# A change to a kernel

A Trainium2 kernel in raw Bass. Each change is traced through the code before it is run; then its result is given, and at the end why.

## The inputs

From the reference program:

~~~python
kernel_name = 'mk_seq_postln_d1_jaxref_r4_f4245a'
_drawn_inputs = setup_inputs
def setup_inputs(seed: int=0):
    np.random.seed(seed)
    _w = jnp.asarray
    def _L0_attn_setup():
        import jax, jax.numpy as jnp
        import numpy as np
        HIDDEN = 1024
        NUM_HEADS = 32
        HEAD_DIM = HIDDEN // NUM_HEADS
        B, S = (2, 256)
        def _alibi_slopes(n):
            start = 2.0 ** (-2.0 ** (-(np.log2(n) - 3)))
            return np.array([start ** (i + 1) for i in range(n)], dtype=np.float32)
        key = jax.random.key(seed)
        k1, k2, k3, k4 = jax.random.split(key, 4)
        hidden_states = jax.random.normal(k1, (B, S, HIDDEN), jnp.float32)
        Wq = jax.random.normal(k2, (HIDDEN, HIDDEN), jnp.float32) * 0.02
        Wkv = jax.random.normal(k3, (HIDDEN, 2 * HEAD_DIM), jnp.float32) * 0.02
        Wo = jax.random.normal(k4, (HIDDEN, HIDDEN), jnp.float32) * 0.02
        return {'hidden_states': hidden_states, 'Wq': Wq, 'Wkv': Wkv, 'Wo': Wo}
    _L0_attn_in = _L0_attn_setup()
    def _L0_ffn_setup():
        import jax, jax.numpy as jnp
        import numpy as np
        RANKS = (8, 16, 32, 64)
        TOPK = 1
        SCALING = 1.0 / 4
        key = jax.random.key(seed)
        ks = jax.random.split(key, 7)
        D_IN, D_OUT, MAX_R, N_RANKS = (1024, 1024, 64, len(RANKS))
        B_, S_ = (4, 512)
        return {'hidden_states': jax.random.normal(ks[0], (B_, S_, D_IN), jnp.float32), 'W': jax.random.normal(ks[1], (D_OUT, D_IN), jnp.float32) * 0.02, 'b': jax.random.normal(ks[2], (D_OUT,), jnp.float32) * 0.02, 'A': jax.random.normal(ks[3], (MAX_R, D_IN), jnp.float32) * 0.02, 'B': jnp.zeros((D_OUT, MAX_R), jnp.float32) + jax.random.normal(ks[4], (D_OUT, MAX_R), jnp.float32) * 0.02, 'gate_w': jax.random.normal(ks[5], (N_RANKS, D_IN), jnp.float32) * 0.02, 'gate_b': jax.random.normal(ks[6], (N_RANKS,), jnp.float32) * 0.02}
    _L0_ffn_in = _L0_ffn_setup()
    _d = {'L0_attn_hidden_states': _L0_attn_in['hidden_states'], 'L0_attn_Wq': _L0_attn_in['Wq'], 'L0_attn_Wkv': _L0_attn_in['Wkv'], 'L0_attn_Wo': _L0_attn_in['Wo'], 'L0_ffn_W': _L0_ffn_in['W'], 'L0_ffn_b': _L0_ffn_in['b'], 'L0_ffn_A': _L0_ffn_in['A'], 'L0_ffn_B': _L0_ffn_in['B'], 'L0_ffn_gate_w': _L0_ffn_in['gate_w'], 'L0_ffn_gate_b': _L0_ffn_in['gate_b']}
    _x0 = _d['L0_attn_hidden_states']
    _d['L0_attn_hidden_states'] = jax.random.normal(jax.random.fold_in(jax.random.key(seed), 1), (2, 2048, 1024), dtype=_x0.dtype)
    del _x0
    return _d
def setup_inputs(seed=0):
    import zlib
    import numpy as np
    out = dict(_drawn_inputs(seed))
    spreads = {}
    factors = {'L0_ffn_b': 3.406, 'L0_ffn_gate_b': 23.337}
    for name, (base, spread) in spreads.items():
        noise = np.random.default_rng([zlib.crc32(name.encode()), seed]).standard_normal(out[name].shape)
        drawn = base * np.exp(spread * noise) if base else spread * noise
        out[name] = jnp.asarray(drawn.astype(out[name].dtype))
    for name, factor in factors.items():
        out[name] = (out[name] * factor).astype(out[name].dtype)
    return out
~~~

## The kernel

This version passes the check below. Parts that the changes do not touch are left out, as marked.

~~~python
from contextlib import ExitStack
import numpy as np
import concourse.bass as bass
from concourse import mybir
ALU = mybir.AluOpType
ACT = mybir.ActivationFunctionType
AX = mybir.AxisListType
F32 = mybir.dt.float32
F32R = mybir.dt.float32r
BF16 = mybir.dt.bfloat16
I32 = mybir.dt.int32
P = 128
B, T, D = 2, 2048, 1024
NH, DH = 32, 32
DC = D // P
GH = P // DH
HG = NH // GH
QB = 512
NSEG = T // QB
QT = QB // P
SCALE = DH ** -0.5
EPS = 1e-5
MASKED = -1.0e30
START = 1
PROBS = 6
KR = 3 * DH + 1
RANKS = (8, 16, 32, 64)
NRK = len(RANKS)
RM = max(RANKS)
WX = D + RM + NRK
WCH = WX // 3
NTT = B * T // P
DIST0 = NSEG * QT - QT
def alibi_slopes(n):
    start = 2.0 ** (-2.0 ** (-(np.log2(n) - 3)))
    return [float(np.float32(start ** (i + 1))) for i in range(n)]
def ktiles(s):
    return QT * (s + 1)
TILES_B = HG * GH * sum(ktiles(s) for s in range(NSEG))
STEPS_B = TILES_B // GH
def tiles_before(s, u):
    return HG * GH * sum(ktiles(x) for x in range(s)) + u * (GH * ktiles(s))
def steps_before(s, u):
    return HG * sum(ktiles(x) for x in range(s)) + u * ktiles(s)
def pairs_summed(s):
    return ktiles(s) // 2 - 1 if s else 0
PAIRS_B = HG * sum(pairs_summed(s) for s in range(NSEG))
def pairs_before(s, u):
    return HG * sum(pairs_summed(x) for x in range(s)) + u * pairs_summed(s)
def parity(s, u0, n=3):
    return (HG * s + u0) % n
def bank_of(count):
    return count % 3
def slot_of(count):
    return count % PROBS
def a_chunks(s):
    return [(h, t, c, QB if c < s else (t + 1) * P) for c in range(s + 1) for h in range(GH) for t in range(QT)]
Q_SPACE = 0.5
X_SPACE = (1, 1.5, 2.5, 2.5)
RECIP_AT = ((2, 4, 6, 8, 9), (5, 19, 28, 29, 30), (14, 26, 44, 45, 46), (20, 36, 60, 61, 62))
def plan_step(s, has_a, sa, has_q, prep, has_r):
    n = ktiles(s)
    slots = n * GH
    chunks = a_chunks(sa) if has_a else []
    a_slots = slots - (7 if s else 6)
    at = {}
    for i, x in enumerate(chunks):
        at.setdefault(i * a_slots // len(chunks), []).append(("A", x))
    if has_a:
        at.setdefault(a_slots, []).append(("CV", 0))
        at.setdefault(a_slots + 2, []).append(("CT", 0))
    space = X_SPACE[s]
    misc = [(space, ("X", j)) for j in range(DC)] + [(1, ("KV", 0)), (space, ("VT", 0))] if prep else []
    if has_q:
        misc += [(1 if s else Q_SPACE, ("Q", j)) for j in range(DC)]
        misc += [(min(s + 1, 3), ("QE", h)) for h in range(GH)]
    place = 1.0
    for width, x in misc:
        at.setdefault(min(a_slots - 1, int(place)), []).append(x)
        place += width
    if has_q:
        at.setdefault(min(a_slots - 1, int(place)) if s else slots - 1, []).append(("WS", 0))
    out = []
    recip_at = {x: part for part, x in enumerate(RECIP_AT[s])}
    summed = pairs_summed(s)
    for k in range(n):
        for h in range(GH):
            i = k * GH + h
            out += [x for x in at.get(i, []) if x[0] == "X"]
            out.append(("S", (k, h)))
            if has_r and i in recip_at:
                out.append(("R", recip_at[i]))
            out += [x for x in at.get(i, []) if x[0] != "X"]
            if k and h == 1:
                out.append(("PV", k - 1))
            if h == 3 and k > 2 * summed:
                out.append(("SM", k - 1))
            if h == 3 and k >= 4 and k % 2 == 0 and k // 2 - 2 < summed:
                out.append(("SP", k // 2 - 2))
        if k % 2 and k // 2 < summed:
            out.append(("ADD", k // 2))
    if summed:
        out.append(("SP", summed - 1))
    out += [("PV", n - 1), ("SM", n - 1)]
    out.append(("OE", 0))
    return out
def program(nc, x, wq, wkv, wo, w, bias, la, lb, gate_w, gate_b, out):
    nc.disable_value_cache = True
    slopes = alibi_slopes(NH)
    att = nc.dram_tensor("att_scratch", (B * NSEG * HG, QT, P, P), F32, kind="Internal").ap()
    slope_rows = nc.dram_tensor("slope_rows", (NH, QB), F32, kind="Internal").ap()
    xb = x.rearrange("b (s t p) d -> b s p t d", t=QT, p=P)
    xt = x.rearrange("b (i p) d -> (b i) p d", p=P)
    ot = out.rearrange("b (i p) d -> (b i) p d", p=P)
    wq_v = wq.rearrange("(c p) (g m) -> g p c m", p=P, m=P)
    wo_v = wo.rearrange("(c p) n -> c p n", p=P)
    w_v = w.rearrange("(o p) n -> o p n", p=P)
    with ExitStack() as ctx:
        def sem(name):
            return ctx.enter_context(nc.semaphore(name))
        def sb(c, name, shape, dt):
            return c.enter_context(nc.sbuf_tensor(name, shape, dt))
        def pb(c, name, shape, dt=F32):
            return c.enter_context(nc.psum_tensor(name, shape, dt))
        ident = sb(ctx, "ident", [P, P], F32)
        attention(nc, sb, pb, sem, slopes, xb, wq_v, wkv, att, slope_rows, ident)
        feed_forward(nc, sb, pb, sem, xt, ot, wo_v, w_v, bias, la, lb, gate_w, gate_b, att, ident)
def attention(nc, sb, pb, sem, slopes, xb, wq_v, wkv, att, slope_rows, ident):
    with ExitStack() as ctx:
        identb = sb(ctx, "identb", [P, P], BF16)
        maskb = sb(ctx, "maskb", [P, P], BF16)
        maskt = sb(ctx, "maskt", [P, P], BF16)
        ones = sb(ctx, "ones", [P, DH], F32)
        slope = sb(ctx, "slope", [P, NH], F32)
        slope4 = sb(ctx, "slope4", [P, NH, QT], F32)
        dist_i = sb(ctx, "dist_i", [P, DIST0 + QT], I32)
        dist = sb(ctx, "dist", [P, DIST0 + QT], F32)
        alibi = sb(ctx, "alibi", [P, NH, DIST0 + QT], F32)
        slope_row = sb(ctx, "slope_row", [NH, QB], F32R)
        kpos_i = sb(ctx, "kpos_i", [P, T], I32)
        xs = sb(ctx, "xs", [P, QT, D], F32)
        xh = sb(ctx, "xh", [P, DC, QB], F32R)
        xl = sb(ctx, "xl", [P, DC, QB], F32R)
        wkv_raw = sb(ctx, "wkv_raw", [P, DC, 2 * DH], F32)
        wkvh = sb(ctx, "wkvh", [P, DC, P], F32R)
        wkvl = sb(ctx, "wkvl", [P, DC, P], F32R)
        wq_raw = sb(ctx, "wq_raw", [P, DC, P], F32)
        wqh = sb(ctx, "wqh", [P, DC, P], F32R)
        wql = sb(ctx, "wql", [P, DC, P], F32R)
        kmax = sb(ctx, "kmax", [P, T], F32R)
        kexp = sb(ctx, "kexp", [P, T], F32R)
        vt_sb = sb(ctx, "vt_sb", [P, QB], F32)
        val = sb(ctx, "val", [P, T // P, DH], F32)
        qst = [sb(ctx, f"qst{i}", [P, GH, QB], F32R) for i in range(3)]
        mxp = sb(ctx, "mxp", [P, GH * QT, NSEG], F32)
        mx = sb(ctx, "mx", [P, GH * QT], F32)
        shift = sb(ctx, "shift", [P, GH * QT], F32)
        shift_t = sb(ctx, "shift_t", [GH * QT, P], F32R)
        prob = [sb(ctx, f"prob{i}", [P, GH, QB], F32) for i in range(PROBS)]
        o_sb = sb(ctx, "o_sb", [P, QB], F32)
        s_sb = sb(ctx, "s_sb", [P, QB], F32)
        r_sb = sb(ctx, "r_sb", [P, QB], F32)
        at_sb = sb(ctx, "at_sb", [P, QB], F32)
        ps_s = [pb(ctx, f"ps_s{i}", [P, QB]) for i in range(2)]
        ps_a = [pb(ctx, f"ps_a{i}", [P, QB]) for i in range(3)]
        ps_o = pb(ctx, "ps_o", [P, QB])
        ps_sum = pb(ctx, "ps_sum", [P, QB])
        ps_m = pb(ctx, "ps_m", [P, QB])
        def turned_in(s, j):
            return ps_m if s else ps_a[j % 2]
        counters = []
        def counter(name):
            counters.append(sem(name))
            return counters[-1]
        pool_c = sem("pool_c")
        vec_c = sem("vec_c")
        pe_c = sem("pe_c")
        rows_out = sem("rows_out")
        wkv_in = sem("wkv_in")
        went_on = sem("went_on")
        x_in = counter("x_in")
        wq_in = counter("wq_in")
        xt_ps = counter("xt_ps")
        xh_done = counter("xh_done")
        xl_done = counter("xl_done")
        kv_ps = counter("kv_ps")
        kv_hi = counter("kv_hi")
        kv_lo = counter("kv_lo")
        kv_done = counter("kv_done")
        vt_ps = counter("vt_ps")
        vt_done = counter("vt_done")
        wqh_done = counter("wqh_done")
        wql_done = counter("wql_done")
        q_ps = counter("q_ps")
        qh_done = counter("qh_done")
        ql_done = counter("ql_done")
        stack_in = counter("stack_in")
        c_max = counter("c_max")
        c_vec = counter("c_vec")
        c_ps = counter("c_ps")
        c_out = counter("c_out")
        c_in = counter("c_in")
        o_copied = counter("o_copied")
        r_done = counter("r_done")
        at_done = counter("at_done")
        at_out = counter("at_out")
        s_full = counter("s_full")
        e_done = counter("e_done")
        a_full = counter("a_full")
        a_done = counter("a_done")
        pv_done = counter("pv_done")
        pair_done = counter("pair_done")
        sm_done = counter("sm_done")
        VEC_C = 2 * NH + 3 + 2 * QT + 8
        UB = NSEG * HG
        def walk(eng, prologue, unit_step, epilogue):
            with eng.Fori(0, B) as b:
                prologue(b)
                for s in range(NSEG):
                    more = s + 1 < NSEG
                    if s == 0:
                        for u in range(HG - 2):
                            unit_step(b, s, u, u, plan_step(s, True, s, True, False, u > 0))
                    else:
                        with eng.Fori(0, 2) as i:
                            for j in range(3):
# ... lines 227 to 230 left out
        def ahead(s, u, d, const):
            return (s, u + d) if const + d < HG else (s + 1, const + d - HG)
        def unit_no(b, s, u):
            return b * UB + (HG * s) + u
        taken = []
        def counts(eng, b, s, u):
            taken.append(eng)
            values = (unit_no(b, s, u), START + b * TILES_B + tiles_before(s, u),
                      START + b * STEPS_B + steps_before(s, u))
            regs = [eng.alloc_register(f"{name}_{len(taken)}") for name in ("unit", "tiles", "steps")]
            for reg, value in zip(regs, values):
                eng.reg_mov(reg, value)
            return tuple(eng.snap(reg, min_val=low) for reg, low in zip(regs, (0, START, START)))
        with nc.Block() as start:
            @start.sync
            def _(sp):
                for c in counters:
                    sp.sem_inc(c, START)
        block = ctx.enter_context(nc.Block())
        @block.sync
        def _(sp):
# ... lines 252 to 255 left out
            def last_row(buf):
                return qst[buf][3 * DH:KR].bitcast(F32)
            def load_x(b, s, batch=None):
                sp.wait_ge(xt_ps, START + DC * (b * NSEG + s))
                sp.dma_start(xs[:], xb[b, s] if batch is None else xb[batch, 0]).then_inc(x_in, 16)
            def load_wq(number, u):
                sp.wait_ge(wql_done, START + number)
                sp.dma_start(wq_raw[:], wq_v[u]).then_inc(wq_in, 16)
            def put_slopes(b, s, u, buf, old_tiles):
                g = unit_no(b, s, u)
                sp.wait_ge(s_full, START + old_tiles)
                sp.wait_ge(stack_in, START + 32 * g)
                rows = slope_rows[bass.ds(u * GH, GH)].rearrange("(a h) t -> a h t", a=1)
                sp.dma_start(last_row(buf), rows).then_inc(stack_in, 16)
            def repeat_q(b, s, u, buf):
                g = unit_no(b, s, u)
                sp.wait_ge(ql_done, START + GH * (g + 1))
                sp.dma_start(qst[buf][DH:2 * DH].bitcast(F32), qst[buf][0:DH].bitcast(F32)).then_inc(stack_in, 16)
            def put_shift(b, s, u, buf):
                sp.wait_ge(c_out, START + unit_no(b, s, u) + 1)
                sp.dma_start(last_row(buf), shift_t[:].bitcast(F32)).then_inc(c_in, 16)
            def store_before(g):
                sp.wait_ge(at_done, START + g)
                sp.dma_start(att[g - 1].rearrange("t p q -> p t q"),
                             at_sb[:].rearrange("p (t q) -> p t q", t=QT)).then_inc(at_out, 16)
            def prologue(b):
                for u in range(2):
                    put_slopes(b, 0, u, u, b * TILES_B)
                    load_wq(b * UB + u + 1, u + 1)
                    repeat_q(b, 0, u, u)
                put_shift(b, 0, 0, 0)
            def step(b, s, u, const, plan):
                if ("QE", 0) in plan:
# ... lines 289 to 291 left out
                    load_wq(unit_no(b, s, u) + 3, (u + 3) % HG)
                if s == 0 and const == 0:
                    load_x(b, 1)
                if const == HG - 1 and s + 2 < NSEG:
                    load_x(b, s + 2)
                for what, arg in plan:
                    if what == "R" and arg == QT:
                        store_before(unit_no(b, s, u))
                    if what == "QE" and arg == GH - 1:
                        repeat_q(b, s2, u2, parity(s, const + 2))
                    if what == "CT":
                        s1, u1 = ahead(s, u, 1, const)
                        put_shift(b, s1, u1, parity(s, const + 1))
            def epilogue(b):
                load_x(b, NSEG, (b + 1) % B)
                store_before(b * UB + UB)
# ... lines 308 to 314 left out
        def _(pool):
# ... lines 316 to 331 left out
            def split_wq(number):
                pool.wait_ge(wqh_done, START + number + 1)
                nc.gpsimd.tensor_tensor(wql[:], wq_raw[:], wqh[:].bitcast(F32), ALU.subtract).then_inc(wql_done, 1)
            def prologue(b):
                for u in range(2):
                    split_wq(b * UB + u + 1)
            def step(b, s, u, const, plan):
                g, tiles, steps = counts(pool, b, s, u)
                for what, arg in plan:
                    if what == "WS":
                        split_wq(g + 3)
                    if what == "R" and arg == QT:
                        divide(g)
                    if what == "ADD":
                        k = 2 * arg
                        c1 = max(0, k + 1 - QT * s) * P
                        even, odd = (prob[slot_of(steps_before(s, const) + k + i)] for i in range(2))
                        pool.wait_ge(e_done, tiles + GH * (k + 2))
                        pool.wait_ge(pv_done, steps + (k + 1))
                        nc.gpsimd.tensor_tensor(even[:, :, c1:], even[:, :, c1:], odd[:, :, c1:],
                                                ALU.add).then_inc(pair_done, 1)
            def divide(g):
                pool.wait_ge(r_done, START + QT * g)
                pool.wait_ge(at_out, START + 16 * (g - 1))
                nc.gpsimd.tensor_tensor(at_sb[:], o_sb[:], r_sb[:], ALU.mult).then_inc(at_done, 1)
            split_wq(0)
            walk(pool, prologue, step, lambda b: divide(b * UB + UB))
        @block.scalar
        def _(act):
            def split_x(b, s, j):
                n = DC * (b * NSEG + s) + j
                act.wait_ge(xt_ps, START + n + 1)
                nc.scalar.activation(xh[:, j], turned_in(s, j)[:], ACT.Copy).then_inc(xh_done, 1)
            def split_wq(number):
                act.wait_ge(wq_in, START + 16 * (number + 1))
                act.wait_ge(q_ps, START + number)
                nc.scalar.activation(wqh[:], wq_raw[:], ACT.Copy).then_inc(wqh_done, 1)
            def take_q(number, buf, old_tiles, heads=range(GH)):
                for h in heads:
                    if h == 0:
                        act.wait_ge(q_ps, START + 1 + number)
                        act.wait_ge(s_full, old_tiles)
                    nc.scalar.activation(qst[buf][0:DH, h], ps_m[h * DH:(h + 1) * DH], ACT.Copy,
                                         scale=SCALE).then_inc(qh_done, 1)
            def prologue(b):
                for j in range(DC):
                    split_x(b, 0, j)
                for u in range(2):
                    take_q(b * UB + u, u, START + b * TILES_B)
                    split_wq(b * UB + u + 1)
            def step(b, s, u, const, plan):
                g, tiles, steps = counts(act, b, s, u)
                for what, arg in plan:
                    if what == "X":
                        split_x(b, s + 1, arg)
                    if what == "WS":
                        split_wq(g + 3)
                    if what == "QE":
                        take_q(g + 2, parity(s, const + 2), tiles, [arg])
                    if what == "S":
                        k, h = arg
                        c0 = max(0, k - QT * s) * P
                        slot = slot_of(steps_before(s, const) + k)
                        bank = h % 2
                        act.wait_ge(s_full, tiles + (GH * k + h + 1))
                        if h == 0:
                            early = s == 0 and steps_before(s, const) + k < PROBS
                            act.wait_ge(sm_done, steps + (-steps_before(s, const) if early else k + 1 - PROBS))
                        nc.scalar.activation(prob[slot][:, h, c0:], ps_s[bank][:, c0:], ACT.Exp,
                                             bias=alibi_of(u, h, k - QT * s)).then_inc(e_done, 1)
                    if what == "OE":
                        act.wait_ge(sm_done, steps + ktiles(s))
                        act.wait_ge(at_done, START + g)
                        nc.scalar.activation(o_sb[:], ps_o[:], ACT.Copy).then_inc(o_copied, 1)
                        nc.scalar.activation(s_sb[:], ps_sum[:], ACT.Copy).then_inc(o_copied, 1)
            def alibi_of(u, h, dist_tiles):
                return alibi_c[:, bass.ds((u * GH + h) * (DIST0 + QT) + DIST0 + dist_tiles, 1)]
            alibi_c = alibi[:].rearrange("p h j -> p (h j)")
            act.wait_ge(vec_c, VEC_C)
            split_wq(0)
            walk(act, prologue, step, lambda b: None)
        @block.vector
        def _(dve):
            for h in range(NH):
                nc.vector.memset(slope[:, h:h + 1], slopes[h]).then_inc(vec_c, 1)
            nc.vector.memset(kexp[3 * DH:KR].bitcast(F32), 1.0).then_inc(vec_c, 1)
            dve.wait_ge(pool_c, 7)
            nc.vector.tensor_copy(dist[:], dist_i[:]).then_inc(vec_c, 1)
            nc.vector.tensor_copy(kmax[3 * DH:KR], kpos_i[3 * DH:KR]).then_inc(vec_c, 1)
            dve.wait_ge(vec_c, NH + 3)
            slope4_c = slope4[:].rearrange("p h t -> p (h t)")
            for t in range(QT):
                nc.vector.tensor_copy(slope4[:, :, t], slope[:]).then_inc(vec_c, 1)
            for h in range(NH):
                nc.vector.tensor_scalar(alibi[:, h], dist[:], slopes[h], None, ALU.mult).then_inc(vec_c, 1)
            dve.wait_ge(pe_c, 1)
            for t in range(QT):
                nc.vector.tensor_copy(slope_row[:, t * P:(t + 1) * P], ps_m[0:NH, 0:P]).then_inc(vec_c, 1)
            dve.wait_ge(wkv_in, 16)
            for r in range(3):
                nc.vector.tensor_copy(wkvh[:, :, r * DH:(r + 1) * DH], wkv_raw[:, :, 0:DH]).then_inc(vec_c, 1)
            nc.vector.tensor_copy(wkvh[:, :, 3 * DH:P], wkv_raw[:, :, DH:2 * DH]).then_inc(vec_c, 1)
            dve.wait_ge(vec_c, 2 * NH + 3 + 2 * QT + 4)
            for r in range(3):
                cols = slice(r * DH, (r + 1) * DH)
                nc.vector.tensor_tensor(wkvl[:, :, cols], wkv_raw[:, :, 0:DH], wkvh[:, :, cols].bitcast(F32),
                                        ALU.subtract).then_inc(vec_c, 1)
            nc.vector.tensor_tensor(wkvl[:, :, 3 * DH:P], wkv_raw[:, :, DH:2 * DH],
                                    wkvh[:, :, 3 * DH:P].bitcast(F32), ALU.subtract).then_inc(vec_c, 1)
            def split_x(b, s, j):
                n = DC * (b * NSEG + s) + j
                dve.wait_ge(xh_done, START + n + 1)
                nc.vector.tensor_tensor(xl[:, j], turned_in(s, j)[:], xh[:, j].bitcast(F32), ALU.subtract).then_inc(xl_done, 1)
            def take_kv(b, s):
                sg = b * NSEG + s
                cols = slice(s * QB, (s + 1) * QB)
                dve.wait_ge(kv_ps, START + sg + 1)
                if s == 0:
# ... lines 450 to 457 left out
            def take_v(b, s):
                sg = b * NSEG + s
                dve.wait_ge(vt_ps, START + sg + 1)
                nc.vector.tensor_copy(val[:, s * QT:(s + 1) * QT], ps_m[:, 0:QT * DH].rearrange(
                    "p (t d) -> p t d", t=QT)).then_inc(vt_done, 1)
            def take_q(g, buf, heads=range(GH)):
                for h in heads:
                    dve.wait_ge(qh_done, GH * g + (START + h + 1))
                    nc.vector.scalar_tensor_tensor(qst[buf][2 * DH:3 * DH, h], ps_m[h * DH:(h + 1) * DH], SCALE,
                                                   qst[buf][0:DH, h].bitcast(F32), ALU.mult,
                                                   ALU.subtract).then_inc(ql_done, 1)
            def maximum(tiles, i, chunk, bank):
                h, t, c, cols = chunk
                dve.wait_ge(a_full, tiles + (i + 1))
                nc.vector.tensor_reduce(mxp[:, h * QT + t, c:c + 1], ps_a[bank][:, 0:cols], AX.X,
                                        ALU.max).then_inc(a_done, 1)
            def shifts(g, tiles, s, u):
                dve.wait_ge(a_done, tiles + GH * ktiles(s))
                nc.vector.tensor_reduce(mx[:], mxp[:, :, 0:s + 1], AX.X, ALU.max).then_inc(c_max, 1)
                dve.wait_ge(c_max, START + g + 1)
                nc.vector.scalar_tensor_tensor(shift[:], slope4_c[:, bass.ds(u * (GH * QT), GH * QT)], float(QB * s),
                                               mx[:], ALU.mult, ALU.subtract).then_inc(c_vec, 1)
                dve.wait_ge(c_ps, START + g + 1)
                dve.wait_ge(c_in, START + 16 * g)
                nc.vector.tensor_copy(shift_t[:], ps_m[0:GH * QT, 0:P]).then_inc(c_out, 1)
            def divide(g, part):
                cols = slice(part * P, (part + 1) * P)
                dve.wait_ge(o_copied, START + 2 * g)
                dve.wait_ge(at_done, START + g - 1)
                nc.vector.reciprocal(r_sb[:, cols], s_sb[:, cols]).then_inc(r_done, 1)
            def prologue(b):
                for j in range(DC):
                    split_x(b, 0, j)
                take_kv(b, 0)
                take_v(b, 0)
                take_q(b * UB, 0)
                for i, chunk in enumerate(a_chunks(0)):
                    maximum(START + b * TILES_B, i, chunk, bank_of(i))
                take_q(b * UB + 1, 1)
                shifts(b * UB, START + b * TILES_B, 0, 0)
            def step(b, s, u, const, plan):
                g, tiles, steps = counts(dve, b, s, u)
                i = 0
                for what, arg in plan:
# ... lines 502 to 509 left out
                    if what == "A":
                        maximum(tiles + GH * ktiles(s), i, arg,
                                bank_of(tiles_before(*ahead(s, const, 1, const)) + i))
                        i += 1
                    if what == "CV":
                        shifts(g + 1, tiles + GH * ktiles(s), *ahead(s, u, 1, const))
                    if what == "R" and arg < QT:
                        divide(g, arg)
            def epilogue(b):
                for part in range(QT):
                    divide(b * UB + UB, part)
            walk(dve, prologue, step, epilogue)
        @block.tensor
        def _(pe):
            pe.wait_ge(pool_c, 11)
            pe.wait_ge(vec_c, NH)
            nc.tensor.transpose(ps_m[0:NH, 0:P], slope[:], ident[:]).then_inc(pe_c, 1)
            pe.wait_ge(vec_c, VEC_C)
            def turn_x(b, s, j, g):
                sg = b * NSEG + s
                if j == 0:
                    pe.wait_ge(x_in, START + 16 * (sg + 1))
                    pe.wait_ge(c_out, START + g)
                if s == 0:
                    if j == 0:
                        pe.wait_ge(a_done, START + b * TILES_B)
                    elif j > 1:
                        pe.wait_ge(xl_done, START + DC * sg + j - 1)
                elif j:
                    pe.wait_ge(xl_done, START + DC * sg + j)
                for t in range(QT):
                    last = nc.tensor.transpose(turned_in(s, j)[:, t * P:(t + 1) * P], xs[:, t, j * P:(j + 1) * P], ident[:])
                last.then_inc(xt_ps, 1)
            def three(ps, wh, wl, mh, ml, start, stop):
                nc.tensor.matmul(ps, wh, mh, start=start, stop=False)
                nc.tensor.matmul(ps, wh, ml, start=False, stop=False)
                return nc.tensor.matmul(ps, wl, mh, start=False, stop=stop)
            def project_kv(b, s):
                sg = b * NSEG + s
                pe.wait_ge(xh_done, START + DC * (sg + 1))
                pe.wait_ge(xl_done, START + DC * (sg + 1))
                for j in range(DC):
                    last = three(ps_m[:], wkvh[:, j], wkvl[:, j], xh[:, j], xl[:, j], j == 0, j == DC - 1)
                last.then_inc(kv_ps, 1)
            def turn_v(b, s):
                sg = b * NSEG + s
                pe.wait_ge(kv_done, START + sg + 1)
                pe.sem_inc(went_on, 1)
                for t in range(QT):
                    last = nc.tensor.transpose(ps_m[:, t * DH:(t + 1) * DH], vt_sb[3 * DH:P, t * P:(t + 1) * P],
                                               ident[3 * DH:P, 3 * DH:P])
                last.then_inc(vt_ps, 1)
            def project_q(g, j):
                if j == 0:
                    pe.wait_ge(wqh_done, START + g + 1)
                    pe.wait_ge(wql_done, START + g + 1)
                last = three(ps_m[:], wqh[:, j], wql[:, j], xh[:, j], xl[:, j], j == 0, j == DC - 1)
                if j == DC - 1:
                    last.then_inc(q_ps, 1)
            def scores_for_max(g, tiles, first, s, i, chunk, buf, bank):
                h, t, c, cols = chunk
                ps = ps_a[bank]
                if i == 0:
                    pe.wait_ge(stack_in, START + 32 * (g + 1))
                pe.wait_ge(a_done, tiles + (0 if first and i < 3 else i - 2))
                last = nc.tensor.matmul(ps[:, 0:cols], qst[buf][0:KR, h, t * P:(t + 1) * P],
                                        kmax[0:KR, c * QB:c * QB + cols], start=True, stop=c < s)
                if c == s:
                    last = nc.tensor.matmul(ps[:, cols - P:cols], identb[:], maskb[:], start=False, stop=True)
                last.then_inc(a_full, 1)
            def turn_shift(g):
                pe.wait_ge(c_vec, START + g + 1)
                nc.tensor.transpose(ps_m[0:GH * QT, 0:P], shift[:], ident[:]).then_inc(c_ps, 1)
            def prologue(b):
                for j in range(DC):
                    turn_x(b, 0, j, b * UB)
                project_kv(b, 0)
                turn_v(b, 0)
                pe.wait_ge(vt_done, START + b * NSEG + 1)
                for j in range(DC):
                    project_q(b * UB, j)
                for i, chunk in enumerate(a_chunks(0)):
                    scores_for_max(b * UB, START + b * TILES_B, True, 0, i, chunk, 0, bank_of(i))
                    if i == 0:
                        pe.wait_ge(ql_done, START + GH * (b * UB + 1))
                    if i % 2:
                        project_q(b * UB + 1, i // 2)
                pe.wait_ge(ql_done, START + GH * (b * UB + 2))
                turn_shift(b * UB)
            def step(b, s, u, const, plan):
                g, tiles, steps = counts(pe, b, s, u)
                buf = parity(s, const)
                i = 0
                for what, arg in plan:
                    if what == "X":
                        turn_x(b, s + 1, arg, g + 1)
                    if what == "KV":
                        project_kv(b, s + 1)
                    if what == "VT":
                        turn_v(b, s + 1)
                    if what == "Q":
                        if arg == 0 and ("VT", 0) in plan:
                            pe.wait_ge(vt_done, START + b * NSEG + s + 2)
                        elif arg == 0:
                            pe.wait_ge(c_out, START + g + 1)
                        project_q(g + 2, arg)
                    if what == "A":
                        scores_for_max(g + 1, tiles + GH * ktiles(s), False, ahead(s, 0, 1, const)[0], i, arg,
                                       parity(s, const + 1),
                                       bank_of(tiles_before(*ahead(s, const, 1, const)) + i))
                        i += 1
                    if what == "CT":
                        if ("QE", 0) in plan:
                            pe.wait_ge(ql_done, START + GH * (g + 3))
                        else:
                            pe.wait_ge(c_out, START + g + 1)
                        turn_shift(g + 1)
                    if what == "S":
                        k, h = arg
                        c0 = max(0, k - QT * s) * P
                        bank = h % 2
                        if arg == (0, 0):
                            pe.wait_ge(c_in, START + 16 * (g + 1))
                        early = s == 0 and const == 0 and GH * k + h < 2
                        pe.wait_ge(e_done, tiles + (0 if early else GH * k + h - 1))
                        diagonal = k >= QT * s
                        last = nc.tensor.matmul(ps_s[bank][:, c0:], kexp[0:KR, k * P:(k + 1) * P],
                                                qst[buf][0:KR, h, c0:], start=True, stop=not diagonal)
                        if diagonal:
                            last = nc.tensor.matmul(ps_s[bank][:, c0:c0 + P], identb[:], maskt[:], start=False,
                                                    stop=True)
                        last.then_inc(s_full, 1)
                    if what == "PV":
                        if arg == ktiles(s) - 1:
                            pe.wait_ge(e_done, tiles + GH * (arg + 1))
                        if arg == 0:
                            pe.wait_ge(o_copied, START + 2 * g)
                        over_keys(s, const, ps_o, val[:, arg], arg).then_inc(pv_done, 1)
                    if what == "SM":
                        over_keys(s, const, ps_sum, ones[:], arg).then_inc(sm_done, 1)
                    if what == "SP":
                        pe.wait_ge(pair_done, START + b * PAIRS_B + pairs_before(s, u) + arg + 1)
                        over_keys(s, const, ps_sum, ones[:], 2 * arg).then_inc(sm_done, 2)
            def over_keys(s, const, ps, weights, k):
                c0 = max(0, k - QT * s) * P
                slot = slot_of(steps_before(s, const) + k)
                for h in range(GH):
                    last = nc.tensor.matmul(ps[h * DH:(h + 1) * DH, c0:], weights, prob[slot][:, h, c0:],
                                            start=k == 0, stop=k == ktiles(s) - 1)
                return last
            walk(pe, prologue, step, lambda b: None)
def feed_forward(nc, sb, pb, sem, xt, ot, wo_v, w_v, bias, la, lb, gate_w, gate_b, att, ident):
    with ExitStack() as ctx:
        woh = sb(ctx, "woh", [P, DC, D], F32R)
        wol = sb(ctx, "wol", [P, DC, D], F32R)
        wth = sb(ctx, "wth", [P, DC, WX], F32R)
        wtl = sb(ctx, "wtl", [P, DC, WX], F32R)
        bth = sb(ctx, "bth", [RM, D], F32R)
        btl = sb(ctx, "btl", [RM, D], F32R)
        bias_b = sb(ctx, "bias_b", [P, D], F32)
        gate_bb = sb(ctx, "gate_bb", [P, NRK], F32)
        col_i = sb(ctx, "col_i", [P, RM], I32)
        col = sb(ctx, "col", [P, RM], F32)
        rank_step = sb(ctx, "rank_step", [P, NRK - 1], F32)
        at_raw = sb(ctx, "at_raw", [P, HG, P], F32)
        ath = [sb(ctx, f"ath{i}", [P, HG, P], F32R) for i in range(2)]
        atl = [sb(ctx, f"atl{i}", [P, HG, P], F32R) for i in range(2)]
        x_sb = sb(ctx, "x_sb", [P, D], F32)
        y_sb = sb(ctx, "y_sb", [P, D], F32)
        h_sb = sb(ctx, "h_sb", [P, D], F32)
        hb_sb = sb(ctx, "hb_sb", [P, D], F32)
        hth = sb(ctx, "hth", [P, DC, P], F32R)
        htl = sb(ctx, "htl", [P, DC, P], F32R)
        z_sb = [sb(ctx, f"z_sb{i}", [P, D], F32) for i in range(2)]
        stat = [sb(ctx, f"stat{i}", [P, 2, 6], F32) for i in range(2)]
        mv = [sb(ctx, f"mv{i}", [P, 2], F32) for i in range(2)]
        var = [sb(ctx, f"var{i}", [P, 1], F32) for i in range(2)]
        root = [sb(ctx, f"root{i}", [P, 1], F32) for i in range(2)]
        inv = [sb(ctx, f"inv{i}", [P, 1], F32) for i in range(2)]
        sq = [sb(ctx, f"sq{i}", [P, 1], F32) for i in range(2)]
        half = [sb(ctx, f"half{i}", [P, 1], F32) for i in range(2)]
        rstd = [sb(ctx, f"rstd{i}", [P, 1], F32) for i in range(2)]
        gate = sb(ctx, "gate", [P, NRK], F32)
        taken = sb(ctx, "taken", [P, NRK - 1], F32)
        width = sb(ctx, "width", [P, 1], F32)
        t_sb = sb(ctx, "t_sb", [P, RM], F32)
        tth = sb(ctx, "tth", [RM, P], F32R)
        ttl = sb(ctx, "ttl", [RM, P], F32R)
        ps_y = pb(ctx, "ps_y", [P, 2, 512])
        ps_t = pb(ctx, "ps_t", [P, 2, 512])
        ps_z = pb(ctx, "ps_z", [P, 3, 512])
        ps_l = pb(ctx, "ps_l", [P, 512])
        counters = []
        def counter(name):
            counters.append(sem(name))
            return counters[-1]
        went_on = sem("went_on_2")
        const_in = sem("const_in")
# ... lines 708 to 736 left out
        NZ = 3
        RAW = 2 * DC + 2
        RB = len(raw_buf)
        filled = lambda c: 16 * (c // RB + (2 if c == 2 * DC else 1))
        def walk(eng, prologue, step):
            prologue()
            with eng.Fori(0, NTT // QT - 1) as a:
                for j in range(QT):
                    step(a * QT + j, a, j, True, True)
            for j in range(QT):
                step(NTT - QT + j, NTT // QT - 1, j, j + 1 < QT, j + 2 < QT)
        def if_used_wait(eng, n, par):
            if not (isinstance(n, int) and n < 2):
                eng.wait_ge(y_ps, START + n - 1)
        def tile_after(a, j, d):
            return a + (j + d) // QT, (j + d) % QT
        def turned(ps):
            return ps[:].rearrange("p a (k r) -> p (a k) r", r=P)
        def piece(p):
            return slice(p * WCH, (p + 1) * WCH)
        last_piece = D - (NZ - 1) * WCH
        with nc.Block() as start:
            @start.sync
            def _(sp):
                for c in counters:
                    sp.sem_inc(c, START)
        block = ctx.enter_context(nc.Block())
        @block.sync
        def _(sp):
            sp.dma_start(bias_b[:], bias.partition_broadcast(P)).then_inc(const_in, 16)
            sp.dma_start(gate_bb[:], gate_b.partition_broadcast(P)).then_inc(const_in, 16)
            for c in range(RAW):
# ... lines 769 to 775 left out
                elif c == 2 * DC:
                    sp.dma_start(raw[0:RM], la).then_inc(raw_in[c % RB], 16)
                    sp.dma_start(raw[RM:RM + NRK], gate_w).then_inc(raw_in[c % RB], 16)
                else:
                    sp.dma_start(raw[:, 0:DC * RM].rearrange("p (o r) -> p o r", o=DC),
                                 lb.rearrange("(o p) r -> p o r", p=P)).then_inc(raw_in[c % RB], 16)
            def load_at(n, a, t):
                sp.wait_ge(ath_done, START + n)
                sp.wait_ge(atl_done, START + n)
                sp.dma_start(at_raw[:], att_tiles[a, t]).then_inc(at_in, 16)
            def load_x(n):
                sp.wait_ge(y_done, START + n)
                sp.dma_start(x_sb[:], xt[n]).then_inc(x2_in, 16)
            att_tiles = att.rearrange("(a g) t p q -> a t p g q", g=HG)
            def prologue():
                load_at(0, 0, 0)
                load_x(0)
                load_at(1, 0, 1)
            def step(n, a, j, has_next, has_after):
                if has_next:
                    load_x(n + 1)
                if has_after:
                    load_at(n + 2, *tile_after(a, j, 2))
                sp.wait_ge(o_done, START + n + 1)
                sp.dma_start(ot[n], z_sb[j % 2][:]).then_inc(o_out[j % 2], 16)
# ... lines 801 to 804 left out
        def _(pool):
            nc.gpsimd.iota(col_i[:], [[1, RM]], base=-RANKS[0], channel_multiplier=0).then_inc(f_c, 1)
            for r in range(NRK - 1):
                nc.gpsimd.memset(rank_step[:, r:r + 1], float(RANKS[r + 1] - RANKS[r])).then_inc(f_c, 1)
            pool.wait_ge(const_in, 32)
            def add_bias(n):
                pool.wait_ge(h_done, START + n + 1)
                pool.wait_ge(z_done, START + 2 * n)
                nc.gpsimd.tensor_tensor(hb_sb[:], h_sb[:], bias_b[:], ALU.add).then_inc(hb_done, 1)
            walk(pool, lambda: add_bias(0),
                 lambda n, a, j, has_next, has_after: add_bias(n + 1) if has_next else None)
        @block.scalar
        def _(act):
            for c in range(RAW):
                if c < DC:
                    act.wait_ge(raw_in[c % RB], filled(c))
                    nc.scalar.activation(woh[:, c], raw_buf[c % RB][:], ACT.Copy).then_inc(raw_hi, 1)
                else:
                    act.wait_ge(raw_ps, c - DC + 1)
                    src = turned(ps_t if c % 2 else ps_y)
                    if c < 2 * DC:
                        o = c - DC
                        nc.scalar.activation(wth[:, :, o * P:(o + 1) * P], src, ACT.Copy).then_inc(raw_hi, 1)
                    elif c == 2 * DC:
                        nc.scalar.activation(wth[:, :, D:WX], src[:, :, 0:RM + NRK], ACT.Copy).then_inc(raw_hi, 1)
                    else:
                        nc.scalar.activation(bth[:].rearrange("r (o p) -> r o p", p=P), src[0:RM],
                                             ACT.Copy).then_inc(raw_hi, 1)
            def split_at(n, par):
                act.wait_ge(at_in, START + 16 * (n + 1))
                if_used_wait(act, n, par)
                nc.scalar.activation(ath[par][:], at_raw[:], ACT.Copy).then_inc(ath_done, 1)
            def take_root(i, n):
                act.wait_ge(ln[i]["var"], START + n + 1)
                nc.scalar.activation(root[i][:], var[i][:], ACT.Sqrt).then_inc(ln[i]["root"], 1)
            def prologue():
                split_at(0, 0)
                split_at(1, 1)
                take_root(0, 0)
            def step(n, a, j, has_next, has_after):
                act.wait_ge(t_ps, START + n + 1)
                nc.scalar.activation(hth[:], turned(ps_t), ACT.Copy).then_inc(hth_done, 1)
                if has_next:
                    take_root(0, n + 1)
                act.wait_ge(l_ps, START + n + 1)
                nc.scalar.activation(tth[:], ps_l[0:RM, 0:P], ACT.Copy).then_inc(tth_done, 1)
                if has_after:
                    split_at(n + 2, j % 2)
                take_root(1, n)
            walk(act, prologue, step)
        @block.vector
        def _(dve):
            for c in range(RAW):
                dve.wait_ge(raw_hi, c + 1)
                src = turned(ps_t if c % 2 else ps_y)
                if c < DC:
                    nc.vector.tensor_tensor(wol[:, c], raw_buf[c % RB][:], woh[:, c].bitcast(F32),
# ... lines 862 to 866 left out
                elif c == 2 * DC:
                    nc.vector.tensor_tensor(wtl[:, :, D:WX], src[:, :, 0:RM + NRK], wth[:, :, D:WX].bitcast(F32),
                                            ALU.subtract).then_inc(raw_lo, 1)
                else:
                    nc.vector.tensor_tensor(btl[:].rearrange("r (o p) -> r o p", p=P), src[0:RM],
                                            bth[:].rearrange("r (o p) -> r o p", p=P).bitcast(F32),
# ... lines 873 to 877 left out
            def split_at(n, par):
                dve.wait_ge(ath_done, START + n + 1)
                if_used_wait(dve, n, par)
                nc.vector.tensor_tensor(atl[par][:], at_raw[:], ath[par][:].bitcast(F32),
                                        ALU.subtract).then_inc(atl_done, 1)
# ... lines 883 to 904 left out
            def first_norm(n):
                dve.wait_ge(y_ps, START + n + 1)
                dve.wait_ge(x2_in, START + 16 * (n + 1))
                nc.vector.tensor_tensor(y_sb[:], ps_y[:].rearrange("p a n -> p (a n)"), x_sb[:],
                                        ALU.add).then_inc(y_done, 1)
                dve.wait_ge(y_done, START + n + 1)
                dve.wait_ge(t_ps, START + n)
                dve.wait_ge(hb_done, START + n)
                norm(0, n, y_sb[:], h_sb[:], h_done)
# ... lines 914 to 944 left out
            def prologue():
                split_at(0, 0)
                split_at(1, 1)
                first_norm(0)
            def step(n, a, j, has_next, has_after):
                dve.wait_ge(hth_done, START + n + 1)
                nc.vector.tensor_tensor(htl[:], turned(ps_t), hth[:].bitcast(F32), ALU.subtract).then_inc(htl_done, 1)
                if has_next:
                    first_norm(n + 1)
                choose(n)
                if has_after:
                    split_at(n + 2, j % 2)
                second_norm(n, j, a * (QT // 2) + j // 2)
            walk(dve, prologue, step)
        @block.tensor
        def _(pe):
            for c in range(DC, RAW):
                pe.wait_ge(raw_in[c % RB], filled(c))
                pe.wait_ge(raw_lo, c - 1)
                raw, ps = raw_buf[c % RB], ps_t if c % 2 else ps_y
                for k in range(DC):
                    dst = ps[:, k // QT, (k % QT) * P:(k % QT + 1) * P]
                    if c < 2 * DC:
                        last = nc.tensor.transpose(dst, raw[:, k * P:(k + 1) * P], ident[:])
                    elif c == 2 * DC:
                        last = nc.tensor.transpose(dst[:, 0:RM + NRK], raw[0:RM + NRK, k * P:(k + 1) * P],
                                                   ident[0:RM + NRK, 0:RM + NRK])
                    else:
                        last = nc.tensor.transpose(dst[0:RM], raw[:, k * RM:(k + 1) * RM], ident[:])
                last.then_inc(raw_ps, 1)
            pe.wait_ge(raw_lo, RAW)
            def first_product(n, par):
# ... lines 977 to 979 left out
                for half_no in range(2):
                    cols = slice(half_no * 512, (half_no + 1) * 512)
                    ps = ps_y[:, half_no]
                    for c in range(HG):
                        first, end = c == 0, c == HG - 1
                        nc.tensor.matmul(ps, ath[par][:, c], woh[:, c, cols], start=first, stop=False)
                        nc.tensor.matmul(ps, ath[par][:, c], wol[:, c, cols], start=False, stop=False)
                        last = nc.tensor.matmul(ps, atl[par][:, c], woh[:, c, cols], start=False, stop=end)
                last.then_inc(y_ps, 1)
            def second_product(n, p):
                ps = ps_z[:, p, 0:WCH]
                for c in range(DC):
                    nc.tensor.matmul(ps, hth[:, c], wth[:, c, piece(p)], start=c == 0, stop=False,
                                     skip_group_check=True)
                    nc.tensor.matmul(ps, hth[:, c], wtl[:, c, piece(p)], start=False, stop=False,
                                     skip_group_check=True)
                    last = nc.tensor.matmul(ps, htl[:, c], wth[:, c, piece(p)], start=False, stop=False,
                                            skip_group_check=True)
                return last
            def step(n, a, j, has_next, has_after):
                pe.wait_ge(h_done, START + n + 1)
# ... lines 1001 to 1028 left out
_INS = ["L0_attn_hidden_states", "L0_attn_Wq", "L0_attn_Wkv", "L0_attn_Wo", "L0_ffn_W", "L0_ffn_b", "L0_ffn_A",
        "L0_ffn_B", "L0_ffn_gate_w", "L0_ffn_gate_b"]
def kernel(**inputs):
# ... lines 1032 to 1035 left out
    for name in _INS:
        a = np.ascontiguousarray(inputs[name])
        arrays[f"in_{name}"] = a
        args.append(nc.dram_tensor(f"in_{name}", a.shape, mybir.dt.from_np(a.dtype), kind="ExternalInput").ap())
    out = nc.dram_tensor("out", (B, T, D), F32, kind="ExternalOutput").ap()
    program(nc, *args, out)
    r = run_bass_kernel_spmd(nc, [arrays], core_ids=[0])
    return r.results[0]["out"]
~~~

## The check

Each version is built for the chip and then run in the instruction-level simulator with its race detector on. The run must end, and the outputs must be finite and agree with the reference within bounds. A version can fail by a data race, a semaphore race, a deadlock, NaN or inf, wrong values, a read of memory that it has not written, or a refusal by the build. The simulator fills memory that was never written with NaN and refuses most reads of bytes that still belong to an earlier tile.

## Change 1, to the kernel above

~~~diff
--- before.py
+++ after.py
@@ -50,7 +50,9 @@
 def parity(s, u0, n=3):
     return (HG * s + u0) % n
 def bank_of(count):
-    return count % 3
+    return count % 2
+def score_bank(s, const, k, h):
+    return (GH * (steps_before(s, const) + k) + h) % 3
 def slot_of(count):
     return count % PROBS
 def a_chunks(s):
@@ -161,8 +163,8 @@
         s_sb = sb(ctx, "s_sb", [P, QB], F32)
         r_sb = sb(ctx, "r_sb", [P, QB], F32)
         at_sb = sb(ctx, "at_sb", [P, QB], F32)
-        ps_s = [pb(ctx, f"ps_s{i}", [P, QB]) for i in range(2)]
-        ps_a = [pb(ctx, f"ps_a{i}", [P, QB]) for i in range(3)]
+        ps_s = [pb(ctx, f"ps_s{i}", [P, QB]) for i in range(3)]
+        ps_a = [pb(ctx, f"ps_a{i}", [P, QB]) for i in range(2)]
         ps_o = pb(ctx, "ps_o", [P, QB])
         ps_sum = pb(ctx, "ps_sum", [P, QB])
         ps_m = pb(ctx, "ps_m", [P, QB])
@@ -392,7 +394,7 @@
                         k, h = arg
                         c0 = max(0, k - QT * s) * P
                         slot = slot_of(steps_before(s, const) + k)
-                        bank = h % 2
+                        bank = score_bank(s, const, k, h)
                         act.wait_ge(s_full, tiles + (GH * k + h + 1))
                         if h == 0:
                             early = s == 0 and steps_before(s, const) + k < PROBS
@@ -571,7 +573,7 @@
                 ps = ps_a[bank]
                 if i == 0:
                     pe.wait_ge(stack_in, START + 32 * (g + 1))
-                pe.wait_ge(a_done, tiles + (0 if first and i < 3 else i - 2))
+                pe.wait_ge(a_done, tiles + (0 if first and i < 2 else i - 1))
                 last = nc.tensor.matmul(ps[:, 0:cols], qst[buf][0:KR, h, t * P:(t + 1) * P],
                                         kmax[0:KR, c * QB:c * QB + cols], start=True, stop=c < s)
                 if c == s:
@@ -627,11 +629,11 @@
                     if what == "S":
                         k, h = arg
                         c0 = max(0, k - QT * s) * P
-                        bank = h % 2
+                        bank = score_bank(s, const, k, h)
                         if arg == (0, 0):
                             pe.wait_ge(c_in, START + 16 * (g + 1))
-                        early = s == 0 and const == 0 and GH * k + h < 2
-                        pe.wait_ge(e_done, tiles + (0 if early else GH * k + h - 1))
+                        early = s == 0 and const == 0 and GH * k + h < 3
+                        pe.wait_ge(e_done, tiles + (0 if early else GH * k + h - 2))
                         diagonal = k >= QT * s
                         last = nc.tensor.matmul(ps_s[bank][:, c0:], kexp[0:KR, k * P:(k + 1) * P],
                                                 qst[buf][0:KR, h, c0:], start=True, stop=not diagonal)
@@ -640,8 +642,7 @@
                                                     stop=True)
                         last.then_inc(s_full, 1)
                     if what == "PV":
-                        if arg == ktiles(s) - 1:
-                            pe.wait_ge(e_done, tiles + GH * (arg + 1))
+                        pe.wait_ge(e_done, tiles + GH * (arg + 1))
                         if arg == 0:
                             pe.wait_ge(o_copied, START + 2 * g)
                         over_keys(s, const, ps_o, val[:, arg], arg).then_inc(pv_done, 1)
~~~

### Trace

1. The hunks in order.
   - `bank_of`: `count % 3` becomes `count % 2`; it picks a `ps_a` bank for PE (`scores_for_max`) and DVE (`maximum`).
   - New `score_bank(s, const, k, h)`: a running score count mod 3.
   - `ps_s` goes from 2 to 3 tensors, `ps_a` from 3 to 2.
   - ACT "S": `bank = h % 2` becomes `score_bank(...)`.
   - `scores_for_max`: the `a_done` wait goes from `i - 2` (first: `i < 3`) to `i - 1` (first: `i < 2`).
   - PE "S": the bank, plus the `e_done` wait from `- 1` to `- 2`, `early` from `< 2` to `< 3`.
   - PE "PV": the `e_done` wait now runs for every `arg`, not only the last.

2. Space. Each `[P, QB]` F32 tensor is 512 × 4 = 2048 bytes, one bank. 3 + 2 + `ps_o` + `ps_sum` + `ps_m` = 8 banks, the same 8 as before. No SBUF changes.

3. Who indexes `ps_a`? `turned_in(s, j)` returns `ps_a[j % 2]` for s = 0, which needs indices 0 and 1 only; both exist. The others go through `bank_of`, now 0 or 1. No index 2 survives in the printed lines.

4. Do PE and DVE agree on the `ps_a` bank, and does the sequence alternate across units? Both compute `bank_of(tiles_before(*ahead(s, const, 1, const)) + i)`. `tiles_before` is a sum of multiples of GH·ktiles = 16(s+1), always even, so the bank is i % 2. A unit has 16(s+1) chunks, also even: the last chunk of a unit uses bank 1 and the next unit opens on bank 0.

5. The `a_done` wait, by number. Let N be the chunks before this unit. Chunk i waits `START + N + i - 1`, so chunks up to N + i - 2 are reduced.
   - i = 0: chunk N-2, the previous bank-0 user, is done.
   - i = 1: chunk N-1, the previous bank-1 user, is done.
   - i = 7: chunk N+5, on bank 1, is done.
   - i = 15: chunk N+13, on bank 1, is done.

   In the prologue `first` is True and i = 0, 1 wait for all N. Before them, `project_kv` waits `xl_done` for all DC pieces, so the transposed-x reads of `ps_a[0]` and `ps_a[1]` by ACT and DVE are over. In the other direction, `turn_x` at j = 0 of batch 1 waits `a_done >= START + TILES_B`, covering both banks. The bank reuse is ordered everywhere.

6. `score_bank` inside the dynamic loop: `const` stands for u modulo the loop step, so does one traced value fit both trips? For s > 0 the loop is `Fori(0, 2)` over `range(3)`; the lines forming u (227 to 230) are left out, but `parity(s, const)` mod 3 and `slot_of(steps_before(s, const))` mod 6 use the same convention. Three units add 3·ktiles(s) steps, times GH = 4: 12·ktiles(s), a multiple of 3. The bank is therefore the same on both trips. ACT and PE use the same arguments.

7. Does the score sequence break at the batch edge? TILES_B = 32·(4+8+12+16) = 1280, and 1280 % 3 = 2. Batch 0 ends on score 1279, bank 0 + (1279 % 3) = 1, and 1278 used bank 0. Batch 1 restarts at bank 0 instead of 2. A wait of the plain form would not cover that: score 0 would wait only through 1277 while 1278 sat in bank 0. The `early` test closes it: for s = 0, const = 0 and index < 3, the wait is `tiles + 0`, so all 1280 exps are finished. Score 3 waits `tiles + 1`: score 0, bank 0, is done.

8. Other edges of the score wait. Unit 1 of s = 0, index 0: waits `tiles - 2`, so scores through N-3 are read; N-3 is the previous user of that bank since counts are consecutive within a batch. Index 1 needs N-2, index 2 needs N-1, and the waits give exactly those. Last index of s = 3, 63: waits `tiles + 61`, so score 60 is done, same residue as 63. A PE write never meets an ACT read in one bank, which the Trainium skill's PSUM page makes a hardware error.

9. What relied on the stronger old wait? PV(k-1) is emitted after S(k, 1). Formerly S(k, 1) waited `tiles + 4k`, finishing all exps of step k-1. Now it gives only `tiles + 4k - 1`, leaving `prob[slot][:, 3]` of step k-1 unproven. The PV hunk waits `tiles + GH * (arg + 1)` = `tiles + 4k` for arg = k-1, restoring it.

10. SM and SP read `prob` also. SM(k-1) comes at h = 3 of step k, after PV(k-1) in PE order, so the PV wait covers it; the final SM follows PV(n-1). SP waits `pair_done`, whose Pool producer waits `e_done` and `pv_done` itself.

11. `qst` reuse: did anything lean on PE being only two scores ahead? ACT `take_q` waits `s_full, old_tiles`, all scores of the unit that held the buffer; DVE's half follows `qh_done`; `put_shift` waits `c_out`. `kexp` and `val` overwrites follow `kv_ps` and `vt_ps`, attached to later PE instructions; the TensorE page states matmuls complete in program order. Part of `take_kv` is left out and is untouched by the diff. None depends on `e_done` lookahead.

12. Could the tighter waits deadlock? PV(k-1) demands the same 4k exps at the same plan place that S(k, 1) used to demand just before it. Those exps need S(k-1, 3), already issued, and `sm_done >= steps + k - 6`; for example k-1 = 7 needs two steps summed, and SP(0), adding 2, was issued at k = 4. For `a_done`, PE chunk i needs DVE chunk i-2, earlier in the plan; the printed DVE items ahead of it (R) wait on the previous unit's OE and Pool divide. The DVE branch lines 502 to 509 are left out; their helpers `split_x`, `take_q` and `take_v` wait on PE or ACT items earlier in plan order. CV blocks DVE until CT, but CV sits at `a_slots`, after every A. In the prologue, chunk i interleaves with `project_q`, while DVE runs chunks consecutively; DVE needs nothing from the second projection until they end. No cycle forms.

13. Register expressions: the lowest offsets are `tiles - 2` for `e_done` and `tiles + 16(s+1) - 1` for `a_done`. The former arises only with at least 16 tiles before it, so no wait value is negative. After the `start` block, `e_done` and `a_done` each keep their single incrementing engine, so no new semaphore ambiguity arises.

14. Weighing. The riskiest new access is PV reading the fourth head of `prob` one score earlier than before; it is closed by `pe.wait_ge(e_done, tiles + GH * (arg + 1))`. The next is the batch wrap with 1280 % 3 = 2, closed by `early ... < 3`. No fault was found, so the forecast is a pass.

Verdict before the run: it passes the check (chance of passing: 93 in 100).

### Result

The version passed the check. It also gave the right result on a Trainium2 chip.

## Why change 1 passed

A near version failed with a data race:

~~~text
RaceCondition: Single-core race (core 0)
READ(prob0) without proper synchronization with prior op WRITE(prob0) which is Activation instruction #23, but this READ is only synchronized with Activation instructions through #22.
Prior Instruction I-3864 : ACT Activation wait:S[s_full]>=R[Activation_tmp_3861] out=[dt.float32@prob0_set+1536:[[2048, 128], [1, 512]]] in=[dt.float32@ps_s0_set:[[512, 128], [1, 512]], dt.float32@alibi_set+60:[[512, 128], [1, 1]], 1, 0] func=ActivationFunctionType.Exp  update:S[e_done]++1
[cut]
~~~

From that version to this one:

~~~diff
--- before.py
+++ after.py
@@ -643,6 +643,5 @@
                         last.then_inc(s_full, 1)
                     if what == "PV":
-                        if arg == ktiles(s) - 1:
-                            pe.wait_ge(e_done, tiles + GH * (arg + 1))
+                        pe.wait_ge(e_done, tiles + GH * (arg + 1))
                         if arg == 0:
                             pe.wait_ge(o_copied, START + 2 * g)
~~~

The fault could most easily have entered where PV reads `prob`. In the kernel before the change PV had no `e_done` wait of its own except at its last step. `("PV", k - 1)` follows S(k, 1), and that score's old wait, `tiles + GH * k + h - 1`, is `tiles + 4k` at h = 1, so every exp of step k-1 was finished. With three score banks the wait becomes `... h - 2`, giving `tiles + 4k - 1`: head 3 of step k-1 is unproven.

The line that holds it is `pe.wait_ge(e_done, tiles + GH * (arg + 1))`, now run at every `arg`; for arg = k-1 it asks for `tiles + 4k` again.

The near version kept that wait under `if arg == ktiles(s) - 1`. Its message fits k = 1. The write starts at `prob0_set+1536`, which is 3 × 512, head 3 of slot 0. It is Activation #23, while the read is ordered only through #22, one exp short. The printed message names the buffer and the writer but not the reading instruction; that it is PV(0) is likely. The rule comes from the message and the code: a read must be ordered after its last writer, here by a wait for the count that includes it.

The trace in hindsight. Step 9 decided it: `tiles + 4k` falls to `tiles + 4k - 1` and the PV wait restores it; the near version's message shows that same one-exp gap.

One step is false. Step 14 says PV reads the fourth head "one score earlier than before". PV keeps its place after S(k, 1) and waits for `tiles + 4k`, the count S(k, 1) formerly asked for, as step 12 itself states.

The pass settles, for this run, the deadlock doubt of step 12 and the batch wrap of step 7 (1280 % 3 = 2, closed by `early`). Step 6 rested on the left-out loop lines, and steps 11 and 12 partly on left-out lines. The chip's right result was reported separately.

To carry over. When a wait is loosened because a ring gains a buffer, list the later instructions on that engine that relied on the old count for another buffer, here `prob`, and check that each is again behind a wait that covers its last writer.
